# A change to a kernel

A Trainium2 kernel in raw Bass for eight cores. Each change is traced through the code before it is run; then its result is given, and at the end why.

## The inputs

From the reference program:

~~~python
kernel_name = 'mk_adj_resnorm_d2_adj_256_128d64'
~~~

The reference program's inputs, by name, type and shape, before any split over the cores:

~~~text
x: float32 [8, 2048, 256]
adj: int32 [2048, 2048]
L0_gnn_Wq: float32 [256, 256]
L0_gnn_bq: float32 [256]
L0_gnn_Wk: float32 [256, 256]
L0_gnn_bk: float32 [256]
L0_gnn_Wv: float32 [256, 256]
L0_gnn_bv: float32 [256]
L0_gnn_Wo: float32 [256, 256]
L0_gnn_bo: float32 [256]
L0_gnn_gamma: float32 [256]
L0_gnn_beta: float32 [256]
L1_gnn_W: float32 [256, 256]
L1_gnn_a: float32 [4, 128]
~~~

## The kernel

This version passes the check below. Parts that the changes do not touch are left out, as marked.

~~~python
from contextlib import ExitStack
import concourse.bass as bass
from concourse import mybir
ALU = mybir.AluOpType
ACT = mybir.ActivationFunctionType
AX = mybir.AxisListType
F32 = mybir.dt.float32
F16 = mybir.dt.float16
BF16 = mybir.dt.bfloat16
I32 = mybir.dt.int32
CORES = 8
P = 128
N, F = 2048, 256
H, D = 4, 64
CHUNK = 256
NC = N // CHUNK
NT = N // P
GROUP = 512
NG = N // GROUP
GT = GROUP // P
FT = F // P
DV = D + 1
DX = 2 * DV
HALF = N // 2
HT = HALF // P
CLIP = 80.0
# ... lines 27 to 33 stand in the diff
CTX_LAG, DEN_LAG, ADD_LAG = 4, 4, 5
# ... lines 35 to 42 stand in the diff
def adds_until(k):
# ... lines 44 to 61 stand in the diff
def side_jobs():
    jobs = [(("V", 0, 0), 0, 1), (("V", 0, 1), 1, 1)]
    for tg in range(1, NG):
        for i, job in enumerate((("K", tg, 0), ("K", tg, 1), ("V", tg, 0), ("V", tg, 1))):
# ... lines 66 to 92 stand in the diff
SIDE = 6
PASSES = ([(0, 0, HT), (1, 0, HT), (0, HT, HT), (1, HT, HT), (2, 0, HT), (3, 0, HT), (2, HT, HT)] +
          [(H - 1, t, GT) for t in range(HT, NT, GT)])
# ... lines 96 to 108 stand in the diff
QK = [job for job in PROJECTIONS if job[0] != "V"]
TURNS = [job for job in ORDER if job[0] in ("T1", "T2")]
def build(nc, xT, x, adjT, WqT, WkT, WvT, WoT, bq, bk, bv, bo, gamma, beta, W1, a1, out):
    with ExitStack() as ctx:
        def sb(name, shape, dt):
            return ctx.enter_context(nc.sbuf_tensor(name, shape, dt))
        def sem(name):
            return ctx.enter_context(nc.semaphore(name))
        edge = sb("edge", [P, NT, N], BF16)
        clip_hi = sb("clip_hi", [P, 2, 2, GROUP], BF16)
        adj_in = sb("adj_in", [P, 2, 2, GROUP], I32)
        xt_wh = sb("xt_wh", [P, NT * H * DV], F32)
        xk = sb("xk", [P, 2, GT, F], F32)
# ... lines 122 to 128 left out
        consts = sb("consts", [P, 3], F32)
# ... lines 130 to 138 left out
        shift = sb("shift", [P, HT], F32)
# ... lines 140 to 154 stand in the diff
        gat_x = sb("gat_x", [P, H, NT], F32)
        gat_y = sb("gat_y", [P, H, NT], F32)
        gat_c = sb("gat_c", [P, H, NT], F32)
        gat_den = sb("gat_den", [P, HT], F32)
        gat_rden = sb("gat_rden", [P, HT], F32)
# ... lines 160 to 166 stand in the diff
            at = 0
# ... lines 168 to 183 left out
        turned = w_t[:, 1:3, :, :].rearrange("p w t f -> p (w t f)").rearrange("p (f n) -> p f n", f=FT)
        wh = xt_wh[:, :].rearrange("p (t h d) -> p t h d", t=NT, h=H)
        x1_all = xt_wh[:, 0:NT * F].rearrange("p (t f) -> p t f", f=F)
        w_hi = place["w_hi"].bitcast(BF16).rearrange("p (h t d) -> p h t d", h=H, t=NT)
        w_lo = place["w_lo"].bitcast(F16).rearrange("p (h t d) -> p h t d", h=H, t=NT)
        step_bufs = place["steps"].bitcast(BF16).rearrange("p (u n) -> p u n", u=4)
# ... lines 190 to 199 stand in the diff
        a_bc = adj_in[:, :, :, :].bitcast(F32).rearrange("p s j n -> p s (j n)")
        ps = ctx.enter_context(nc.psum_tensor("ps", [P, 8, 512], F32))
# ... lines 202 to 210 left out
        s_adj = [sem(f"adj_loaded{i}") for i in range(2)]
# ... lines 212 to 218 stand in the diff
        s_lo_v = sem("probs_low_by_vector")
# ... lines 220 to 224 left out
        s_fill = sem("side_filled")
# ... lines 226 to 235 left out
        s_tt = sem("turned_copied")
# ... lines 237 to 240 left out
        s_lnf = sem("first_norm_factors")
# ... lines 242 to 244 left out
        s_ln2 = sem("second_norm_factors")
        s_x1 = sem("x1_made")
        s_x1s = sem("x1_stored")
        s_ab = sem("ab_copied")
        s_ar = sem("a_rows_made")
        s_as = sem("a_rows_stored")
        s_whc = sem("wh_copied")
        s_wh1 = sem("wh_ones_set")
        s_gv = sem("gat_vector")
        s_xy = sem("gat_exps")
# ... lines 255 to 263 stand in the diff
        s_g = sem("g_made")
        s_n = sem("n_made")
        s_o1 = sem("ctx1_filled")
# ... lines 267 to 270 left out
        s_elu = sem("elu_made")
# ... lines 272 to 278 stand in the diff
            return SIDE + JOB[job] % 2
# ... lines 280 to 285 left out
        def used(job):
# ... lines 287 to 289 left out
            return {"V": (s_vl, 2 * g + i + 1), "bias": (s_bias, 1),
                    "T1": (s_tt, TURNS.index(job) + 1 if job in TURNS else 0),
                    "T2": (s_tt, TURNS.index(job) + 1 if job in TURNS else 0),
                    "Wo": (s_rs, 2 * g + i + 1), "Wh": (s_whc, 2 * g + i + 1),
# ... lines 294 to 303 stand in the diff
            def load_adj(s):
                g, c = divmod(s, NC)
                if s >= 2:
                    sp.wait_ge(s_edge, s - 1)
                src = adjT[c * CHUNK:(c + 1) * CHUNK, g * GROUP:(g + 1) * GROUP].rearrange("(j p) n -> p j n", p=P)
                sp.dma_start(adj_in[:, s % 2, :, :], src).then_inc(s_adj[s % 2], DMA)
# ... lines 310 to 336 left out
            def store_x1(g):
                sp.wait_ge(s_x1, g + 1)
                dst = x1_dram[g * GROUP:(g + 1) * GROUP, :].rearrange("(t p) f -> p t f", p=P)
                sp.dma_start(dst, xk[:, g % 2, :, :]).then_inc(s_x1s, DMA)
# ... lines 341 to 360 left out
            for s in range(STEPS):
# ... lines 362 to 367 left out
                if g == 0 and c == 7:
                    for p in range(FT):
                        stack_q(1, p)
# ... lines 371 to 381 stand in the diff
                if i >= 2:
# ... lines 383 to 392 stand in the diff
            store_a(NG - 1)
            sp.wait_ge(s_as, DMA * NG)
            for i in range(EARLY, LOADS):
# ... lines 396 to 402 stand in the diff
                sp.wait_ge(s_res, i + 1)
                sp.dma_start(o[:, GT * i:GT * i + GT, :], x1_all[:, GT * i:GT * i + GT, :]).then_inc(s_out, DMA)
            for i, done in ((0, (s_resv, 1)), (2, (s_res, NG))):
                sp.wait_ge(*done)
                two = slice(GT * (NG - 1) + i, GT * (NG - 1) + i + 2)
                sp.dma_start(o[:, two, :], x1_all[:, two, :]).then_inc(s_out, DMA)
            sp.wait_ge(s_out, DMA * (NG + 1))
        @block.gpsimd
        def _(pool):
# ... lines 412 to 419 left out
            nc.gpsimd.affine_select(out=ident[:, :], in_=ident[:, :], compare_op=ALU.not_equal, fill=1.0,
# ... lines 421 to 428 stand in the diff
                                        ALU.subtract).then_inc(s_lo_p, 1)
# ... lines 430 to 433 left out
            def add_biases(g, i):
                if g == 0:
                    pool.wait_ge(s_bias, 1)
                pool.wait_ge(s_xk[g % 2], DMA * (g // 2 + 1))
                add_to_x(g, bias_all, i).then_inc(s_xb, 1)
            def add_beta(g, i):
                if g == 0:
                    pool.wait_ge(s_diff, 1)
                pool.wait_ge(s_rs, 2 * g + i + 1)
                add_to_x(g, beta_all, i).then_inc(s_beta, 1)
            def norm_out(g, part, i):
                z = ctx0[:, g % 2, 2 * i:2 * i + 2, :]
                if part == 0:
                    pool.wait_ge(s_ln1, 2 * g + i + 1)
                    nc.gpsimd.tensor_tensor(z, z, gamma_all[:, :].unsqueeze(1).to_broadcast([P, 2, F]),
                                            ALU.mult).then_inc(s_gam, 1)
                else:
                    pool.wait_ge(s_gam, 2 * g + i + 1)
                    pool.wait_ge(s_beta, 2 * g + i + 1)
                    nc.gpsimd.tensor_tensor(z, z, xk[:, g % 2, 2 * i:2 * i + 2, :], ALU.add).then_inc(s_z, 1)
# ... lines 454 to 465 left out
            def ones_of_wh(g):
                pool.wait_ge(s_fill, JOB["Wh", g, 0] + 1)
                nc.gpsimd.memset(wh[:, GT * g:GT * g + GT, :, D:DV].rearrange("p t h d -> p (t h) d"),
                                 1.0).then_inc(s_wh1, 1)
            for k in range(UNITS):
# ... lines 471 to 528 stand in the diff
            pool.wait_ge(s_res, 1)
            norm_factors(GT, s_ln3)
# ... lines 531 to 533 left out
        def _(pe):
# ... lines 535 to 664 left out
            for k in range(UNITS):
                scores0(k)
                if k in PIECE_AT:
                    if PIECE_AT[k][0][0] == "K":
                        pe.wait_ge(s_xt[PIECE_AT[k][0][1]], DMA)
                    side(*PIECE_AT[k])
                if k >= CTX_LAG:
# ... lines 672 to 685 stand in the diff
                if not both:
# ... lines 687 to 693 stand in the diff
                    tok = slice(t * P, t * P + P)
                    for i, w in enumerate((w_hi, w_lo)):
# ... lines 696 to 699 left out
                    rest = edge[:, jt, (t0 + t) * P:(t0 + t + 1) * P] if both else n_bufs[:, made % 4, tok]
                    for w in (w_hi, w_lo):
# ... lines 702 to 730 stand in the diff
                act.wait_ge(s_fill, JOB[job] + 1)
                return ps[:, bank_of(job), :]
# ... lines 733 to 759 left out
            def side(job):
                use = {"Q": high, "K": high, "V": high, "T1": copy_turned, "T2": copy_turned, "Wh": copy_wh,
                       "AT": copy_a}.get(job[0])
                if use:
                    use(job)
            def exp0(k):
# ... lines 766 to 783 stand in the diff
                        last.then_inc(s_x1, 1)
# ... lines 785 to 805 left out
            for k in range(UNITS):
                exp0(k)
                if k >= DEN_LAG:
# ... lines 809 to 846 stand in the diff
                if p >= 4:
                    act.wait_ge(s_elu, p - 3)
                nc.scalar.activation(elu_e[:, p % 4, 0:n, :], ctx1[:, t0:t0 + n, h * D:h * D + D],
                                     ACT.Exp).then_inc(s_ee, 1)
            def result(t):
                act.wait_ge(s_ln3, max(t // GT, 1))
                done = nc.scalar.activation(x1_all[:, t, :], ctx1[:, t, :], ACT.Identity,
                                            scale=rstd[:, t % HT:t % HT + 1], bias=shift[:, t % HT:t % HT + 1])
                if t % GT == GT - 1:
# ... lines 856 to 910 stand in the diff
                    result(jt - NT + GT)
# ... lines 912 to 917 left out
        def _(dve):
            steps = 0
            def did(instruction):
                nonlocal steps
                steps += 1
                return instruction.then_inc(s_dve, 1)
            def settled(but=0):
                dve.wait_ge(s_dve, steps - but)
            def filled(job):
                dve.wait_ge(s_fill, JOB[job] + 1)
                return ps[:, bank_of(job), :]
# ... lines 929 to 945 left out
            def finish_bias(job):
                o = filled(job)
                nc.vector.scalar_tensor_tensor(out=bias_all[:, :], in0=o[:, 0:F], scalar=float(NC),
                                               in1=bias_all[:, :], op0=ALU.mult, op1=ALU.add).then_inc(s_bias, 1)
                dve.wait_ge(s_bias, 1)
                nc.vector.tensor_tensor(beta_all[:, :], beta_all[:, :], bias_all[:, :],
                                        ALU.subtract).then_inc(s_diff, 1)
# ... lines 953 to 960 stand in the diff
                s = part // 2
# ... lines 962 to 976 left out
            def resid(job):
                kind, g, i = job
                o = filled(job)
                dve.wait_ge(s_xb, 2 * g + i + 1)
                two = slice(2 * i, 2 * i + 2)
                nc.vector.tensor_tensor(ctx0[:, g % 2, two, :], o.rearrange("p (t f) -> p t f", t=2),
                                        xk[:, g % 2, two, :], ALU.add).then_inc(s_rs, 1)
# ... lines 984 to 991 left out
            def copy_ab(job):
                g = job[1]
                o = filled(job)
                if g >= 1:
                    dve.wait_ge(s_fill, JOB["AT", g - 1, 0] + 1)
                by_part = o[:, 0:GT * 2 * H].rearrange("p (t s h) -> p s h t", s=2, h=H)
                for s in range(2):
                    nc.vector.tensor_copy(ab[:, s, :, GT * g:GT * g + GT], by_part[:, s, :, :])
                nc.vector.tensor_copy(a_group[:, :].rearrange("p (h t) -> p h t", h=H),
                                      by_part[:, 0, :, :]).then_inc(s_ab, 1)
            def greatest(part, kind, ready, tiles):
                if part == 0:
                    dve.wait_ge(s_ab, tiles.stop // GT)
                    nc.vector.tensor_reduce(gat_max[:, :], ab[:, 1, :, tiles], AX.X, ALU.max).then_inc(ready, 1)
                else:
                    o = filled((kind, 0, 0))
                    nc.vector.tensor_reduce(gat_max4[:, :], o[0:H, 0:P], AX.X, ALU.max).then_inc(ready, 1)
                    dve.wait_ge(ready, 2)
                    nc.vector.tensor_scalar(gat_diag[:, :], ident[0:H, 0:H], gat_max4[:, 0:1], None,
# ... lines 1011 to 1049 stand in the diff
                    dve.wait_ge(s_beta, 2 * g + i + 1)
# ... lines 1051 to 1077 stand in the diff
                                               scalar=-CLIP, in1=clip_hi[:, (g * NC + c) % 2, :, :],
                                               op0=ALU.max, op1=ALU.min).then_inc(s_cl, 1)
# ... lines 1080 to 1090 left out
            def add0(k):
# ... lines 1092 to 1095 left out
                acc = ctx0[:, g % 2, :, h * D:h * D + D]
# ... lines 1097 to 1117 stand in the diff
                made = narrow_before(m)
                there = edge[:, jt, t0 * P:(t0 + n) * P]
                dve.wait_ge(s_st, m + 1)
                if m >= 4:
                    dve.wait_ge(s_o1, m - 3)
# ... lines 1123 to 1190 left out
            for k in range(UNITS):
# ... lines 1192 to 1199 left out
                if k >= DEN_LAG:
                    invert0(k - DEN_LAG)
# ... lines 1202 to 1207 stand in the diff
                if 19 <= k < 23:
# ... lines 1209 to 1211 left out
            for k in range(UNITS, UNITS + ADD_LAG):
                add0(k - ADD_LAG)
                if k - DEN_LAG < UNITS:
                    invert0(k - DEN_LAG)
# ... lines 1216 to 1244 stand in the diff
            top = gat_b[:, :].unsqueeze(2).to_broadcast([P, H, NT])
# ... lines 1246 to 1262 stand in the diff
            elu(LAST)
# ... lines 1264 to 1294 left out
~~~

## The check

Each version is built for the chip and then run in the instruction-level simulator with its race detector on. The run must end, and the outputs must be finite and agree with the reference within bounds. A version can fail by a data race, a semaphore race, a deadlock, NaN or inf, wrong values, a read of memory that it has not written, or a refusal by the build. The simulator fills memory that was never written with NaN and refuses most reads of bytes that still belong to an earlier tile.

## Change 1, to the kernel above

~~~diff
--- before.py
+++ after.py
@@ -27,7 +27,6 @@
 EPS = 1e-5
 SHIFT0 = 5.84
 SHIFT1 = 8.3177661667
-STEP = float(2 ** 30)
 UNITS = NG * NC * H
 PER_G = NC * H
 STEPS = NG * NC
@@ -35,8 +34,8 @@
 PROBS, LOWS = 5, 4
 LOW_EVERY = 8
 SLOTS = 3
-PIECES = 2 * H
 PT = NT // 2
+KNOWN = GT * (NG - 1)
 DMA = 16
 def unit(k):
     return k // PER_G, k % PER_G // H, k % H
@@ -44,18 +43,22 @@
     g, c, h = unit(k)
     return g * (PER_G - H) + ((c - 1) * H + h + 1 if c else 0)
 def low_by_vector(k):
-    return k % LOW_EVERY == LOW_EVERY - 1 or k == UNITS - 1
+    return k % LOW_EVERY == LOW_EVERY - 1 or k == UNITS - 3
+def bound_by_scalar(s):
+    return s % 2 == 1
+def bounds(s):
+    by_scalar = sum(bound_by_scalar(i) for i in range(s + 1))
+    return by_scalar, s + 1 - by_scalar
 def lows(k):
     by_vector = sum(low_by_vector(i) for i in range(k + 1))
     return by_vector, k + 1 - by_vector
 def piece(p, jt):
-    if p < EARLY and jt < PT:
-        return p
-    h = PASSES[p][0]
-    return W_PIECES.index((h, jt // PT, h))
+    return next((r for r, (h, t, n) in enumerate(PIECES) if (PASSES[p][0], jt) == (h, t)), None)
 def wide(p, jt):
+    if p < EARLY and jt < KNOWN:
+        return jt < GT or jt % 2 == 0
     if p < H:
-        return jt % 2 == 0 or p < EARLY and jt < PT
+        return jt % 2 == 0
     return p >= LAST - 1 or jt % 2 == 0 or jt in (5, 11)
 def narrow_before(m):
     return sum(not wide(p, jt) for p, jt in SEQ[:m])
@@ -66,27 +69,21 @@
             jobs.append((job, 8 * (tg - 1) + 2 + 2 * i, 2))
     jobs += [(("bias", 0, 0), 26, 1), (("Q", 1, 0), 27, 2), (("Q", 1, 1), 29, 2)]
     for g in range(1, NG):
-        at = [(("T1", g - 1, 0), 6, 1), (("T1", g - 1, 1), 7, 1), (("Wo", g - 1, 0), 9, 2), (("Wo", g - 1, 1), 11, 2)]
+        at = [(("T1", g - 1, 0), 6, 1), (("T1", g - 1, 1), 7, 1), (("Wo", g - 1, 0), 9, 1), (("Wo", g - 1, 1), 10, 1),
+              (("T2", g - 1, 0), 26, 1), (("T2", g - 1, 1), 27, 1), (("AB", g - 1, 0), 29, 2)]
         if g >= 2:
-            at += [(("T2", g - 2, 0), 4, 1), (("T2", g - 2, 1), 5, 1), (("AB", g - 2, 0), 13, 2),
-                   (("AT", g - 2, 0), 16, 1)]
+            at += [(("AT", g - 2, 0), 2, 1), (("Wh", g - 2, 0), 12, 3), (("Wh", g - 2, 1), 15, 3)]
         if g + 1 < NG:
             at += [(("Q", g + 1, 0), 18, 4), (("Q", g + 1, 1), 22, 4)]
-        if g >= 2:
-            first, n = (26, 2) if g + 1 < NG else (18, 4)
-            at += [(("Wh", g - 2, 0), first, n), (("Wh", g - 2, 1), first + n, n)]
-        if g + 1 == NG:
-            at += [(("early max", 0, 0), 27, 1), (("early max", 1, 0), 31, 1)]
         jobs += [(job, PER_G * g + u, n) for job, u, n in sorted(at, key=lambda a: a[1])]
     return jobs
 FIRST_JOBS = [("Q", 0, 0), ("K", 0, 0), ("Q", 0, 1), ("K", 0, 1)]
 SIDE_JOBS = side_jobs()
-DRAIN_JOBS = [("T2", NG - 2, 0), ("T2", NG - 2, 1)]
-NORM_JOBS = [("T1", NG - 1, 0), ("T1", NG - 1, 1), ("Wo", NG - 1, 0), ("Wo", NG - 1, 1)]
-FILL_JOBS = [("AB", NG - 2, 0), ("Wh", NG - 2, 0), ("Wh", NG - 2, 1), ("AT", NG - 2, 0)]
-LAST_JOBS = [("T2", NG - 1, 0), ("T2", NG - 1, 1), ("AB", NG - 1, 0), ("max", 0, 0), ("max", 1, 0),
-             ("Wh", NG - 1, 0), ("Wh", NG - 1, 1), ("AT", NG - 1, 0)]
-ORDER = FIRST_JOBS + [job for job, _, _ in SIDE_JOBS] + DRAIN_JOBS + NORM_JOBS + FILL_JOBS + LAST_JOBS
+LAST_JOBS = [("early max", 0, 0), ("early max", 1, 0), ("AT", NG - 2, 0), ("T1", NG - 1, 0), ("T1", NG - 1, 1),
+             ("Wo", NG - 1, 0), ("Wo", NG - 1, 1), ("Wh", NG - 2, 0), ("Wh", NG - 2, 1), ("T2", NG - 1, 0),
+             ("T2", NG - 1, 1), ("AB", NG - 1, 0), ("max", 0, 0), ("max", 1, 0), ("Wh", NG - 1, 0), ("Wh", NG - 1, 1),
+             ("AT", NG - 1, 0)]
+ORDER = FIRST_JOBS + [job for job, _, _ in SIDE_JOBS] + LAST_JOBS
 JOB = {job: i for i, job in enumerate(ORDER)}
 PIECE_AT = {u + i: (job, i, n) for job, u, n in SIDE_JOBS for i in range(n)}
 ENDED_AT = {u + n - 1: job for job, u, n in SIDE_JOBS}
@@ -96,13 +93,22 @@
 LAST = len(PASSES) - 1
 LOADS = LAST
 EARLY = 2
-SEQ = ([(p, jt) for p in range(EARLY) for jt in range(PT)] + [(p, jt) for p in range(EARLY) for jt in range(PT, NT)] +
-       [(p, jt) for p in range(EARLY, len(PASSES)) for jt in range(NT)])
+FITTED = 4
+def tiles_of(p, jts):
+    return [(p, jt) for jt in jts]
+SEQ = (tiles_of(0, range(KNOWN)) + tiles_of(1, range(KNOWN)) +
+       tiles_of(0, range(KNOWN, NT)) + tiles_of(1, range(KNOWN, NT)) +
+       tiles_of(2, range(KNOWN)) + tiles_of(3, range(GT)) + tiles_of(2, range(KNOWN, NT)) +
+       tiles_of(3, range(GT, KNOWN)) + tiles_of(4, range(GT)) + tiles_of(3, range(KNOWN, NT)) +
+       tiles_of(4, range(GT, NT)) + [(p, jt) for p in range(5, len(PASSES)) for jt in range(NT)])
 M_AT = {tile: m for m, tile in enumerate(SEQ)}
 SCALE_AT = {M_AT[p, NT - 1] + 4: p for p in range(LAST)}
-W_PIECES = [(0, 0, 2), (1, 0, 3), (0, 1, 0), (1, 1, 1), (0, 0, 0), (1, 0, 1), (2, 0, 2), (2, 1, 2), (3, 0, 3), (3, 1, 3)]
-BY_VECTOR = (2, 3)
-W_HIGH_AT = {19 + 8 * i: 4 + i for i in range(len(W_PIECES) - 4)}
+PIECES = [(0, 0, PT), (0, PT, GT), (1, 0, PT), (1, PT, GT), (0, KNOWN, GT), (1, KNOWN, GT),
+          (2, 0, PT), (2, PT, PT), (3, 0, PT), (3, PT, PT)]
+BY_VECTOR = (0,)
+EARLY_PIECES = 4
+W_HIGH_AT = {3: 0, 7: 1, 9: 2, 13: 3, 18: 4, 19: 5, 29: 6, 37: 7, 45: 8, 53: 9}
+FIT_AT = {20: 0, 27: 1, 47: 2, 63: 3}
 ELU_AT = {(4, 5): 0, (4, 9): 1, (4, 13): 2, (5, 6): 3, (5, 12): 4, (6, 6): 5, (7, 9): 6, (8, 9): 7}
 PROJECTED = ("Q", "K", "V")
 PROJECTIONS = [job for job in ORDER if job[0] in PROJECTED]
@@ -140,15 +146,14 @@
         ab = sb("ab", [P, 2, H, NT], F32)
         a_group = sb("a_group", [P, H * GT], F32)
         a_rows = sb("a_rows", [H * GT, P], F32)
-        b_step = sb("b_step", [P, H, NT], F32)
         gat_max = sb("gat_max", [P, H], F32)
         gat_max4 = sb("gat_max4", [H, 1], F32)
         gat_diag = sb("gat_diag", [H, H], F32)
         gat_b = sb("gat_b", [P, H], F32)
         gat_b0 = sb("gat_b0", [P, H], F32)
-        gat_nd0 = sb("gat_nd0", [P, H, PT], F32)
-        gat_x0 = sb("gat_x0", [P, H, PT], F32)
-        gat_y0 = sb("gat_y0", [P, H, PT], F32)
+        gat_nd0 = sb("gat_nd0", [P, H, KNOWN], F32)
+        gat_x0 = sb("gat_x0", [P, H, KNOWN], F32)
+        gat_y0 = sb("gat_y0", [P, H, KNOWN], F32)
         gat_less = sb("gat_less", [P, H], F32)
         gat_fit = sb("gat_fit", [P, 2, H], F32)
         gat_nd = sb("gat_nd", [P, H, NT], F32)
@@ -160,7 +165,7 @@
         sizes = {"q16": 4096, "k16": 4096, "v_hi": NC * H * DV, "v_lo": NC * H * D, "probs": PROBS * 1024, "low": LOWS * 512,
                  "parts": 1024, "ctx": 2048}
         sizes1 = {"w_hi": H * NT * DX // 2, "w_lo": H * NT * DX // 2, "steps": 2 * HALF, "g": 2 * HALF, "n": 2 * HALF,
-                  "ctx1": NT * F, "prod_b": PT * DX}
+                  "ctx1": NT * F, "prods": 2 * PT * DX}
         room = sb("room", [P, max(sum(sizes.values()), sum(sizes1.values()))], F32)
         place = {}
         for layer in (sizes, sizes1):
@@ -190,10 +195,7 @@
         g_bufs = place["g"].bitcast(BF16).rearrange("p (u n) -> p u n", u=4)
         n_bufs = place["n"].bitcast(BF16).rearrange("p (u n) -> p u n", u=4)
         ctx1 = place["ctx1"].rearrange("p (t f) -> p t f", f=F)
-        prod_b = place["prod_b"]
-        prod_a = xk[:, :, :, :].rearrange("p s t f -> p (s t f)")[:, 0:PT * DX]
-        prod_0 = xt_wh[:, GT * (NG - 2) * H * DV:GT * (NG - 1) * H * DV].rearrange("p (t d) -> p t d", d=DX)
-        prods = [b.rearrange("p (t d) -> p t d", d=DX) for b in (prod_a, prod_b)]
+        prods = place["prods"].rearrange("p (u t d) -> p u t d", u=2, t=PT)
         elu_e = w_t[:, :, :, :].rearrange("p w t f -> p (w t f)").rearrange("p (u t d) -> p u t d", u=4, t=HT)
         gat_s = clip_hi[:, :, :, :].rearrange("p s j n -> p (s j n)").bitcast(F32)[:, 0:HT * DV].rearrange(
             "p (t d) -> p t d", d=DV)
@@ -212,7 +214,8 @@
         s_setup = sem("pool_setup")
         s_const = sem("consts_set")
         s_edge = sem("edge_made")
-        s_ch = sem("clip_hi_made")
+        s_ch = sem("clip_hi_made_by_vector")
+        s_ch_a = sem("clip_hi_made_by_scalar")
         s_s0 = sem("scores_filled")
         s_cl = sem("scores_clipped")
         s_e0 = sem("probs_made")
@@ -255,9 +258,11 @@
         s_ge = sem("early_gat_vector")
         s_xy0 = sem("early_gat_exps")
         s_y0 = sem("early_y_made")
+        s_gy = sem("gat_y_negated")
         s_fit = sem("early_sums_fitted")
         s_abc = [sem(f"a_broadcast{i}") for i in range(2)]
-        s_pr = sem("products_made")
+        s_pr = sem("products_made_by_pool")
+        s_pr_v = sem("products_made_by_vector")
         s_wh = sem("w_high_made")
         s_wlo = sem("w_low_made")
         s_st = sem("steps_made")
@@ -272,7 +277,6 @@
         s_ln3 = sem("last_norm_factors")
         s_res = sem("result_made")
         s_resv = sem("last_result_made")
-        s_bst = sem("b_steps_made")
         s_out = sem("out_stored")
         s_dve = sem("vector_steps")
         def bank_of(job):
@@ -294,10 +298,13 @@
                     "AB": (s_ab, g + 1), "AT": (s_ar, g + 1), "max": (s_gv, 2 * g + 2),
                     "early max": (s_ge, 2 * g + 2)}[kind]
         def prod(r):
-            return prod_0 if r < EARLY else prods[r % 2]
+            return prods[:, r % 2, 0:PIECES[r][2], :]
         def piece_tiles(r):
-            h, kh, place_h = W_PIECES[r]
-            return slice(PT * kh, PT * kh + PT), h, place_h
+            h, t, n = PIECES[r]
+            return slice(t, t + n), n, h
+        def products_made(r):
+            by_vector = sum(i in BY_VECTOR for i in range(r + 1))
+            return (s_pr_v, 2 * by_vector) if r in BY_VECTOR else (s_pr, 2 * (r + 1 - by_vector))
         block = ctx.enter_context(nc.Block())
         @block.sync
         def _(sp):
@@ -371,11 +378,11 @@
                 if 1 <= g < NG - 1 and c >= 6:
                     stack_q(g + 1, c - 6)
                 if g >= 2 and c == 0:
-                    store_x1(g - 2)
-                if g >= 2 and c == 1:
                     load_x(g)
-                if g >= 2 and c == 5:
+                if g >= 2 and c == 3:
                     store_a(g - 2)
+                if g >= 1 and c == 7:
+                    store_x1(g - 1)
             def load_a(i):
                 h, t0, _ = PASSES[i]
                 half = t0 // HT
@@ -383,10 +390,9 @@
                     sp.wait_ge(s_st, M_AT[i - 2, NT - 1] + 1)
                 src = a_dram[2 * half:2 * half + 2, h, :].partition_broadcast(P)
                 sp.dma_start(a_bc[:, i % 2, :].rearrange("p (g n) -> p g n", g=2), src).then_inc(s_abc[i % 2], DMA)
-            store_x1(NG - 2)
-            sp.wait_ge(s_edge, STEPS)
             sp.wait_ge(s_as, DMA * 2)
             for i in range(EARLY):
+                sp.wait_ge(s_edge, STEPS - 1 + i)
                 load_a(i)
             store_a(NG - 2)
             store_x1(NG - 1)
@@ -396,7 +402,7 @@
                 load_a(i)
                 if i == 4:
                     sp.wait_ge(s_x1s, DMA * NG)
-                    sp.wait_ge(s_pr, 2 * len(W_PIECES))
+                    sp.wait_ge(*products_made(len(PIECES) - 1))
                     sp.dma_start(x1_all, x1_dram.rearrange("(t p) f -> p t f", p=P)).then_inc(s_x1l, DMA)
             o = out.rearrange("(t p) f -> p t f", p=P)
             for i in range(NG - 1):
@@ -421,8 +427,6 @@
                                     base=0, pattern=[[-1, P]], channel_multiplier=1).then_inc(s_const, 1)
             def low0(k):
                 pool.wait_ge(s_e0, k + 1)
-                if k % H == 1 and k // H + 1 < STEPS:
-                    pool.wait_ge(s_ch, k // H + 2)
                 if k >= LOWS:
                     pool.wait_ge(s_o0, k - LOWS + 1)
                 nc.gpsimd.tensor_tensor(probs_lo[:, k % LOWS, :, :], probs[:, k % PROBS, :, :], probs_hi[:, k % PROBS, :, :],
@@ -471,58 +475,53 @@
                 g, u = divmod(k, PER_G)
                 if not low_by_vector(k):
                     low0(k)
-                if u in (30, 31) and g < NG - 1:
-                    add_biases(g, u - 30)
-                if g >= 1 and u in (15, 27):
-                    if u == 15 and g >= 2:
+                if u in (26, 28):
+                    add_biases(g, u // 2 - 13)
+                if g >= 1 and u in (12, 21):
+                    if u == 12 and g >= 2:
                         pool.wait_ge(s_x1, g - 1)
-                    norm_factors(GT, s_lnf if u == 15 else s_ln2)
-                if g >= 1 and u in (13, 16):
-                    add_beta(g - 1, u // 3 - 4)
-                if g >= 1 and u in (20, 21, 22, 23):
-                    norm_out(g - 1, u // 2 - 10, u % 2)
-                if g >= 2 and u == (30 if g + 1 < NG else 22):
+                    norm_factors(GT, s_lnf if u == 12 else s_ln2)
+                if g >= 1 and u in (13, 14):
+                    add_beta(g - 1, u - 13)
+                if g >= 1 and u in (15, 16, 17, 18):
+                    norm_out(g - 1, (u - 15) // 2, (u - 15) % 2)
+                if g >= 2 and u == 19:
                     ones_of_wh(g - 2)
-            for i in range(2):
-                add_biases(NG - 1, i)
             def products(r):
-                tiles, h, _ = piece_tiles(r)
-                if r == 0:
-                    pool.wait_ge(s_wh1, NG // 2)
-                    pool.wait_ge(s_whc, NG)
-                    pool.wait_ge(s_fill, JOB["Wh", NG - 3, 1] + 1)
-                    pool.wait_ge(s_xy0, 2)
+                tiles, n, h = piece_tiles(r)
+                if tiles.stop > PT:
+                    pool.wait_ge(s_whc, 2 * (NG if tiles.stop > KNOWN else NG - 1))
+                    pool.wait_ge(s_wh1, NG if tiles.stop > KNOWN else NG - 1)
+                if r < EARLY_PIECES:
                     pool.wait_ge(s_y0, 1)
-                elif r == 1:
-                    pool.wait_ge(s_wlo, 1)
                 else:
-                    pool.wait_ge(s_wlo, max(r - 1, BY_VECTOR[-1] + 1))
-                for i, f in enumerate((gat_x0, gat_y0) if r < EARLY else (gat_x, gat_y)):
+                    pool.wait_ge(s_gy, 1)
+                for i, f in enumerate((gat_x0, gat_y0) if r < EARLY_PIECES else (gat_x, gat_y)):
                     nc.gpsimd.tensor_tensor(prod(r)[:, :, i * DV:(i + 1) * DV], wh[:, tiles, h, :],
-                                            f[:, h, tiles].unsqueeze(2).to_broadcast([P, PT, DV]),
+                                            f[:, h, tiles].unsqueeze(2).to_broadcast([P, n, DV]),
                                             ALU.mult).then_inc(s_pr, 1)
             def products_low(r):
-                tiles, _, place_h = piece_tiles(r)
+                tiles, n, h = piece_tiles(r)
                 pool.wait_ge(s_wh, r + 1)
-                nc.gpsimd.tensor_tensor(w_lo[:, place_h, tiles, :], prod(r), w_hi[:, place_h, tiles, :],
+                nc.gpsimd.tensor_tensor(w_lo[:, h, tiles, :], prod(r), w_hi[:, h, tiles, :],
                                         ALU.subtract).then_inc(s_wlo, 1)
-            pool.wait_ge(s_xy0, 2)
-            nc.gpsimd.tensor_scalar(gat_y0[:, :, :], gat_y0[:, :, :], -1.0, 0.0, ALU.mult, ALU.add).then_inc(s_y0, 1)
-            for r in range(len(W_PIECES)):
-                if r not in BY_VECTOR:
-                    products(r)
-                    products_low(r)
-                if r == 1:
-                    norm_factors(GT, s_ln2)
-                if r == 0:
-                    for i in range(2):
-                        add_beta(NG - 1, i)
-                    pool.wait_ge(s_x1, NG - 1)
-                    norm_factors(GT, s_lnf)
-                if r == 1:
-                    pool.wait_ge(s_wlo, EARLY)
-                    ones_of_wh(NG - 2)
-                    ones_of_wh(NG - 1)
+            def whole(r):
+                products(r)
+                products_low(r)
+            products_low(0)
+            for i in range(2):
+                add_beta(NG - 1, i)
+            pool.wait_ge(s_x1, NG - 1)
+            norm_factors(GT, s_lnf)
+            ones_of_wh(NG - 2)
+            whole(1)
+            products(2)
+            norm_factors(GT, s_ln2)
+            products_low(2)
+            whole(3)
+            ones_of_wh(NG - 1)
+            for r in range(EARLY_PIECES, len(PIECES)):
+                whole(r)
             pool.wait_ge(s_x1l, DMA)
             nc.gpsimd.tensor_scalar(x1_all, x1_all, 1.0, -1.0, ALU.mult, ALU.add).then_inc(s_x1m, 1)
             norm_factors(HT, s_ln3)
@@ -672,14 +671,15 @@
                     context0(k - CTX_LAG)
             for k in range(UNITS - CTX_LAG, UNITS):
                 context0(k)
+                if k < UNITS - 1:
+                    side(LAST_JOBS[k - UNITS + CTX_LAG])
             def sums1(m):
                 p, jt = SEQ[m]
                 _, t0, n = PASSES[p]
+                h, made = PASSES[p][0], narrow_before(m)
+                both = wide(p, jt)
                 r = piece(p, jt)
-                h = W_PIECES[r][2]
-                made = narrow_before(m)
-                both = wide(p, jt)
-                if jt % PT == 0:
+                if r is not None:
                     pe.wait_ge(s_wh, r + 1)
                     pe.wait_ge(s_wlo, r + 1)
                 pe.wait_ge(s_g, m + 1)
@@ -687,7 +687,7 @@
                     pe.wait_ge(s_n, made + 1)
                 if jt == 0 and p >= 2:
                     pe.wait_ge(s_c1, p - 1)
-                if jt == PT and p < EARLY:
+                if jt == KNOWN and p < FITTED:
                     pe.wait_ge(s_fit, p + 1)
                 for t in range(n):
                     o = ps[:, 3 * (p % 2) + t // SLOTS, t % SLOTS * DX:(t % SLOTS + 1) * DX]
@@ -702,29 +702,32 @@
                         last = nc.tensor.matmul(o[:, DV:DX], rest, w[:, h, jt, DV:DX],
                                                 start=False, stop=False, skip_group_check=True)
                 last.then_inc(s_o1, 1)
-            for job in DRAIN_JOBS + NORM_JOBS:
-                side(job)
-            for m in range(4):
-                sums1(m)
-            for job in FILL_JOBS:
-                side(job)
-            for m in range(4, 6):
-                sums1(m)
-            for job in LAST_JOBS[:3]:
-                side(job)
-            sums1(6)
-            sums1(7)
+            def sums(m0, m1):
+                for m in range(m0, m1):
+                    sums1(m)
+            for f in range(FT):
+                side(("T1", NG - 1, f))
+            for i in range(2):
+                side(("Wo", NG - 1, i))
+            sums(0, 2)
+            side(("Wh", NG - 2, 0))
+            sums(2, 3)
+            side(("Wh", NG - 2, 1))
+            sums(3, 10)
+            for f in range(FT):
+                side(("T2", NG - 1, f))
+            sums(10, 12)
+            side(("AB", NG - 1, 0))
+            sums(12, 13)
             side(("max", 0, 0))
-            sums1(8)
+            sums(13, 14)
             side(("max", 1, 0))
-            sums1(9)
-            for job in LAST_JOBS[5:7]:
-                side(job)
-            for m in range(10, EARLY * PT):
-                sums1(m)
+            side(("Wh", NG - 1, 0))
+            sums(14, 15)
+            side(("Wh", NG - 1, 1))
+            sums(15, 18)
             side(("AT", NG - 1, 0))
-            for m in range(EARLY * PT, len(SEQ)):
-                sums1(m)
+            sums(18, len(SEQ))
         @block.scalar
         def _(act):
             def filled(job):
@@ -766,18 +769,24 @@
                 act.wait_ge(s_cl, k + 1)
                 nc.scalar.activation(probs[:, k % PROBS, :, :], probs[:, k % PROBS, :, :], ACT.Exp, scale=0.125,
                                      bias=consts[:, 0:1]).then_inc(s_e0, 1)
+            def make_clip(s):
+                g, c = divmod(s, NC)
+                act.wait_ge(s_edge, s + 1)
+                act.wait_ge(s_cl, H * (s - 1))
+                nc.scalar.activation(clip_hi[:, s % 2, :, :], edge[:, 2 * c:2 * c + 2, g * GROUP:(g + 1) * GROUP],
+                                     ACT.Identity, scale=-2 * CLIP, bias=consts[:, 2:3]).then_inc(s_ch_a, 1)
             def apply_norm(g, second, t):
                 act.wait_ge(s_ln2 if second else s_lnf, g + 1)
                 z = ctx0[:, g % 2, t, :]
                 return nc.scalar.activation(xk[:, g % 2, t, :] if second else z, z, ACT.Identity,
                                             scale=rstd[:, t:t + 1], bias=shift[:, t:t + 1])
             def post(g, u):
-                if u in (19, 20):
-                    i = u - 19
+                if u in (14, 15):
+                    i = u - 14
                     apply_norm(g, False, 2 * i)
                     apply_norm(g, False, 2 * i + 1).then_inc(s_ln1, 1)
-                if u in (31, 32):
-                    i = u - 31
+                if u in (23, 24):
+                    i = u - 23
                     apply_norm(g, True, 2 * i)
                     last = apply_norm(g, True, 2 * i + 1)
                     if i == 1:
@@ -809,38 +818,37 @@
                     scale0(k - DEN_LAG)
                 if k in ENDED_AT:
                     side(ENDED_AT[k])
+                if k % H == 2 and k // H + 1 < STEPS and bound_by_scalar(k // H + 1):
+                    make_clip(k // H + 1)
                 if k >= PER_G:
                     post(k // PER_G - 1, k % PER_G)
-                if k >= 2 * PER_G:
-                    post(k // PER_G - 2, k % PER_G + PER_G)
             for k in range(UNITS - DEN_LAG, UNITS):
                 scale0(k)
-                if k == UNITS - DEN_LAG + 1:
-                    post(NG - 2, PER_G)
                 if k == UNITS - 2:
                     act.wait_ge(s_ge, 5)
                     for exps, by in ((gat_x0, -1.0), (gat_y0, -0.2)):
                         nc.scalar.activation(exps[:, :, :], gat_nd0[:, :, :], ACT.Exp, scale=by,
                                              bias=consts[:, 1:2]).then_inc(s_xy0, 1)
-            for job in DRAIN_JOBS:
-                side(job)
+                    side(("AT", NG - 2, 0))
+            for f in range(FT):
+                side(("T1", NG - 1, f))
             def w_high(r):
-                tiles, _, place_h = piece_tiles(r)
-                act.wait_ge(s_pr, 2 * r + 2)
-                if r >= EARLY and place_h >= H - EARLY:
-                    act.wait_ge(s_o1, EARLY * PT)
-                nc.scalar.activation(w_hi[:, place_h, tiles, :], prod(r), ACT.Copy).then_inc(s_wh, 1)
+                tiles, _, h = piece_tiles(r)
+                act.wait_ge(*products_made(r))
+                nc.scalar.activation(w_hi[:, h, tiles, :], prod(r), ACT.Copy).then_inc(s_wh, 1)
             def step(m):
                 p, jt = SEQ[m]
                 h, t0, n = PASSES[p]
                 i = min(p, LOADS - 1)
+                if jt == KNOWN and p < EARLY:
+                    act.wait_ge(s_ab, NG)
                 if jt == 0:
                     act.wait_ge(s_abc[i % 2], DMA * (i // 2 + 1))
                 if m >= 4:
                     act.wait_ge(s_g, m - 3)
                 at = t0 % HT * P
-                nc.scalar.activation(step_bufs[:, m % 4, 0:n * P], a_bc[:, i % 2, at:at + n * P], ACT.Relu, scale=STEP,
-                                     bias=b_step[:, h, jt:jt + 1]).then_inc(s_st, 1)
+                nc.scalar.activation(step_bufs[:, m % 4, 0:n * P], a_bc[:, i % 2, at:at + n * P], ACT.Relu,
+                                     bias=ab[:, 1, h, jt:jt + 1]).then_inc(s_st, 1)
             def elu_exp(p):
                 h, t0, n = PASSES[p]
                 act.wait_ge(s_c1, p + 1)
@@ -856,55 +864,38 @@
                     done.then_inc(s_res, 1)
             def fit(p):
                 h = PASSES[p][0]
-                act.wait_ge(s_o1, (p + 1) * PT)
+                act.wait_ge(s_o1, M_AT[p, KNOWN - 1] + 1)
                 act.wait_ge(s_xy, 5)
                 for k0, k1, ns in ((0, 2, SLOTS), (2, 3, HT - 2 * SLOTS)):
-                    o = ps[:, 3 * p + k0:3 * p + k1, 0:ns * DX].rearrange("p k (s d) -> p k s d", d=DX)
+                    o = ps[:, 3 * (p % 2) + k0:3 * (p % 2) + k1, 0:ns * DX].rearrange("p k (s d) -> p k s d", d=DX)
                     for i in range(2):
                         part = o[:, :, :, i * DV:(i + 1) * DV]
                         last = nc.scalar.activation(part, part, ACT.Copy, scale=gat_fit[:, i, h:h + 1])
                 last.then_inc(s_fit, 1)
-            act.wait_ge(s_bst, 1)
+            def exponentials():
+                act.wait_ge(s_gv, 7)
+                nc.scalar.activation(gat_x[:, :, :], gat_nd[:, :, :], ACT.Exp, scale=-1.0,
+                                     bias=consts[:, 1:2]).then_inc(s_xy, 1)
+                nc.scalar.activation(gat_y[:, :, :], gat_nd[:, :, :], ACT.Exp, scale=-0.2,
+                                     bias=consts[:, 1:2]).then_inc(s_xy, 1)
+                nc.scalar.activation(gat_c[:, :, :], gat_c[:, :, :], ACT.Exp, scale=-0.8).then_inc(s_xy, 1)
+                for i, by in enumerate((1.0, 0.2)):
+                    nc.scalar.activation(gat_fit[:, i, :], gat_less[:, :], ACT.Exp, scale=by).then_inc(s_xy, 1)
+            side_after = {3: [("Wh", NG - 2, 0)], 4: [("Wh", NG - 2, 1)], 11: [("T2", NG - 1, 0), ("T2", NG - 1, 1)],
+                          16: [("Wh", NG - 1, 0)], 17: [("Wh", NG - 1, 1)], 21: [("AT", NG - 1, 0)]}
+            act.wait_ge(s_ab, NG - 1)
             act.wait_ge(s_o0, UNITS)
-            w_high(0)
-            for m in range(6):
-                step(m)
-            w_high(1)
-            act.wait_ge(s_wlo, EARLY)
-            for job in FILL_JOBS:
-                side(job)
-            for m in range(6, 9):
-                step(m)
-            for job in LAST_JOBS[:LAST_JOBS.index(("AB", NG - 1, 0))]:
-                side(job)
-            for m in range(9, 13):
-                step(m)
-            act.wait_ge(s_gv, 7)
-            nc.scalar.activation(gat_x[:, :, :], gat_nd[:, :, :], ACT.Exp, scale=-1.0,
-                                 bias=consts[:, 1:2]).then_inc(s_xy, 1)
-            nc.scalar.activation(gat_y[:, :, :], gat_nd[:, :, :], ACT.Exp, scale=-0.2,
-                                 bias=consts[:, 1:2]).then_inc(s_xy, 1)
-            nc.scalar.activation(gat_c[:, :, :], gat_c[:, :, :], ACT.Exp, scale=-0.8).then_inc(s_xy, 1)
-            for i, by in enumerate((1.0, 0.2)):
-                nc.scalar.activation(gat_fit[:, i, :], gat_less[:, :], ACT.Exp, scale=by).then_inc(s_xy, 1)
-            side(("Wh", NG - 1, 0))
-            side(("Wh", NG - 1, 1))
-            act.wait_ge(s_bst, 2)
-            step(13)
-            step(14)
-            w_high(2)
-            fit(0)
-            step(15)
-            w_high(3)
-            for m in range(16, len(SEQ)):
+            for m in range(len(SEQ)):
                 p, jt = SEQ[m]
                 step(m)
-                if m == 21:
-                    side(("AT", NG - 1, 0))
-                if m == 18:
-                    fit(1)
+                if m == 15:
+                    exponentials()
+                for job in side_after.get(m, ()):
+                    side(job)
                 if m in W_HIGH_AT:
                     w_high(W_HIGH_AT[m])
+                if m in FIT_AT:
+                    fit(FIT_AT[m])
                 if (p, jt - 1) in ELU_AT:
                     elu_exp(ELU_AT[p, jt - 1])
                 if p == LAST - 1 and jt >= NT - GT:
@@ -953,8 +944,6 @@
             def make_clip(s):
                 g, c = divmod(s, NC)
                 dve.wait_ge(s_edge, s + 1)
-                if s >= 2:
-                    dve.wait_ge(s_cl, H * (s - 1))
                 nc.vector.tensor_scalar(clip_hi[:, s % 2, :, :], edge[:, 2 * c:2 * c + 2, g * GROUP:(g + 1) * GROUP],
                                         -2 * CLIP, -CLIP, ALU.mult, ALU.add).then_inc(s_ch, 1)
             def make_wa(part):
@@ -1011,39 +1000,38 @@
                                             ALU.mult).then_inc(ready, 1)
             def post(g, u, j):
                 z = ctx0[:, g % 2, :, :]
-                if u in (11, 13) and j == 2:
-                    resid(("Wo", g, u // 2 - 5))
-                if u in (12, 14) and j == 2:
-                    i = u // 2 - 6
+                if u in (10, 11) and j == 2:
+                    resid(("Wo", g, u - 10))
+                if u in (11, 12) and j == 2:
+                    i = u - 11
                     dve.wait_ge(s_rs, 2 * g + i + 1)
                     statistics(z, (2 * i, 2 * i + 1), 2 * i)
-                if u in (25, 26) and j == 2:
-                    i = u - 25
+                if u in (19, 21) and j == 2:
+                    i = u // 2 - 9
                     dve.wait_ge(s_z, 2 * g + i + 1)
                     statistics(z, (2 * i, 2 * i + 1), 2 * i)
-                if u in (15, 27) and j == 0:
+                if u in (12, 21) and j == 2:
                     spread(GT)
-                if u == PER_G + 14 and j == 2:
+                if u == PER_G - 1 and j == 2:
                     copy_ab(("AB", g, 0))
-                if g == NG - 3 and j == 2 and u in (PER_G + 16, PER_G + 28):
-                    greatest(u == PER_G + 28, "early max", s_ge, slice(0, PT))
+                    if g == NG - 2:
+                        greatest(0, "early max", s_ge, slice(0, KNOWN))
             def post_last():
                 g = NG - 1
                 z = ctx0[:, g % 2, :, :]
                 for i in range(2):
-                    mask1(i)
                     resid(("Wo", g, i))
                     dve.wait_ge(s_rs, 2 * g + i + 1)
                     statistics(z, (2 * i, 2 * i + 1), 2 * i)
-                for m in range(2, 4):
-                    mask1(m)
+                    mask1(i)
                 dve.wait_ge(s_x1, g)
                 spread(GT)
+                masks(2, 3)
                 dve.wait_ge(s_mv, 2 * g + 1)
                 for t in range(GT):
                     did(nc.vector.scalar_tensor_tensor(out=z[:, t, :], in0=z[:, t, :], scalar=mv[:, t, 0:1],
                                                        in1=gamma_all[:, :], op0=ALU.subtract, op1=ALU.mult))
-                copy_ab(("AB", NG - 2, 0))
+                masks(3, 6)
                 settled()
                 dve.wait_ge(s_lnf, NG)
                 for i in range(2):
@@ -1051,27 +1039,32 @@
                     for t in (2 * i, 2 * i + 1):
                         did(nc.vector.scalar_tensor_tensor(out=z[:, t, :], in0=z[:, t, :], scalar=rstd[:, t:t + 1],
                                                            in1=xk[:, g % 2, t, :], op0=ALU.mult, op1=ALU.add))
+                    masks(6 + i, 7 + i)
                 settled()
                 statistics(z, range(GT))
                 spread(GT)
-                for m in range(4, 6):
-                    mask1(m)
+                masks(8, 11)
                 dve.wait_ge(s_ln2, NG)
                 for t in range(GT):
                     last = nc.vector.tensor_scalar(xk[:, g % 2, t, :], z[:, t, :], mv[:, t, 0:1],
                                                    rstd[:, t:t + 1], ALU.subtract, ALU.mult)
                 last.then_inc(s_x1, 1)
+            def masks(m0, m1):
+                for m in range(m0, m1):
+                    mask1(m)
             def beside0(k, j):
                 g, u = divmod(k, PER_G)
                 if g >= 1:
                     post(g - 1, u, j)
-                if g >= 2:
-                    post(g - 2, PER_G + u, j)
             def clip0(k):
                 g, c, h = unit(k)
                 dve.wait_ge(s_s0, k + 1)
                 if h == 0:
-                    dve.wait_ge(s_ch, g * NC + c + 1)
+                    by_scalar, by_vector = bounds(g * NC + c)
+                    if bound_by_scalar(g * NC + c):
+                        dve.wait_ge(s_ch_a, by_scalar)
+                    else:
+                        dve.wait_ge(s_ch, by_vector)
                 if k >= PROBS:
                     dve.wait_ge(s_o0, k - PROBS + 1)
                 nc.vector.scalar_tensor_tensor(out=probs[:, k % PROBS, :, :], in0=ps[:, 2 * (k % 2):2 * (k % 2) + 2, :],
@@ -1097,21 +1090,11 @@
                 o = ps[:, 4 + k % 2, 0:GT * DV].rearrange("p (t d) -> p t d", d=DV)[:, :, 0:D]
                 nc.vector.tensor_tensor(acc, o, acc, ALU.add).then_inc(s_add, 1)
             def products(r):
-                tiles, h, _ = piece_tiles(r)
-                dve.wait_ge(s_wlo, EARLY)
-                dve.wait_ge(s_wh1, NG)
-                dve.wait_ge(s_whc, 2 * NG)
-                dve.wait_ge(s_x1s, DMA * NG)
-                dve.wait_ge(s_fill, JOB["T2", NG - 1, 1] + 1)
-                for i, f in enumerate((gat_x, gat_y)):
+                tiles, n, h = piece_tiles(r)
+                for i, f in enumerate((gat_x0, gat_y0)):
                     nc.vector.tensor_tensor(prod(r)[:, :, i * DV:(i + 1) * DV], wh[:, tiles, h, :],
-                                            f[:, h, tiles].unsqueeze(2).to_broadcast([P, PT, DV]),
-                                            ALU.mult).then_inc(s_pr, 1)
-            def products_low(r):
-                tiles, _, place_h = piece_tiles(r)
-                dve.wait_ge(s_wh, r + 1)
-                nc.vector.tensor_tensor(w_lo[:, place_h, tiles, :], prod(r), w_hi[:, place_h, tiles, :],
-                                        ALU.subtract).then_inc(s_wlo, 1)
+                                            f[:, h, tiles].unsqueeze(2).to_broadcast([P, n, DV]),
+                                            ALU.mult).then_inc(s_pr_v, 1)
             def mask1(m):
                 p, jt = SEQ[m]
                 _, t0, n = PASSES[p]
@@ -1202,6 +1185,7 @@
                 beside0(k, 2)
                 if k % H == 1 and s < STEPS:
                     make_edge(s)
+                if k % H == 2 and s < STEPS and not bound_by_scalar(s):
                     make_clip(s)
                 if ENDED_AT.get(k - 1) in PROJECTIONS:
                     low(ENDED_AT[k - 1])
@@ -1216,29 +1200,26 @@
                 if k == UNITS:
                     low0(UNITS - 1)
                 if k == UNITS + 1:
+                    greatest(1, "early max", s_ge, slice(0, KNOWN))
+                if k == UNITS + 2:
                     o = filled(("early max", 1, 0))
                     nc.vector.tensor_copy(gat_b0[:, :], o[:, 0:H]).then_inc(s_ge, 1)
                     dve.wait_ge(s_ge, 4)
-                    nc.vector.tensor_tensor(gat_nd0[:, :, :], gat_b0[:, :].unsqueeze(2).to_broadcast([P, H, PT]),
-                                            ab[:, 1, :, 0:PT], ALU.subtract).then_inc(s_ge, 1)
-            early = GT * (NG - 2)
-            dve.wait_ge(s_ab, NG - 2)
-            nc.vector.tensor_scalar(b_step[:, :, 0:early], ab[:, 1, :, 0:early], STEP, None,
-                                    ALU.mult).then_inc(s_bst, 1)
-            for f in range(FT):
-                o = filled(("T1", NG - 1, f))
-                dve.wait_ge(s_tt, TURNS.index(("T1", NG - 1, f)))
-                nc.vector.tensor_copy(turned[:, f, :], o).then_inc(s_tt, 1)
+                    nc.vector.tensor_tensor(gat_nd0[:, :, :], gat_b0[:, :].unsqueeze(2).to_broadcast([P, H, KNOWN]),
+                                            ab[:, 1, :, 0:KNOWN], ALU.subtract).then_inc(s_ge, 1)
+            dve.wait_ge(s_xy0, 2)
+            nc.vector.tensor_scalar(gat_y0[:, :, :], gat_y0[:, :, :], -1.0, None, ALU.mult).then_inc(s_y0, 1)
+            dve.wait_ge(s_wh1, NG - 2)
+            dve.wait_ge(s_whc, 2 * (NG - 2))
+            dve.wait_ge(s_y0, 1)
+            products(0)
             post_last()
-            for m in range(6, 10):
-                mask1(m)
+            masks(11, 13)
             copy_ab(("AB", NG - 1, 0))
             greatest(0, "max", s_gv, slice(0, NT))
-            nc.vector.tensor_scalar(b_step[:, :, early:], ab[:, 1, :, early:], STEP, None,
-                                    ALU.mult).then_inc(s_bst, 1)
+            masks(13, 14)
             greatest(1, "max", s_gv, slice(0, NT))
-            mask1(10)
-            mask1(11)
+            masks(14, 15)
             o = filled(("max", 1, 0))
             nc.vector.tensor_copy(gat_b[:, :], o[:, 0:H]).then_inc(s_gv, 1)
             dve.wait_ge(s_gv, 4)
@@ -1246,17 +1227,12 @@
             nc.vector.tensor_tensor(gat_nd[:, :, :], top, ab[:, 1, :, :], ALU.subtract).then_inc(s_gv, 1)
             nc.vector.tensor_tensor(gat_c[:, :, :], top, ab[:, 0, :, :], ALU.add).then_inc(s_gv, 1)
             nc.vector.tensor_tensor(gat_less[:, :], gat_b0[:, :], gat_b[:, :], ALU.subtract).then_inc(s_gv, 1)
+            masks(15, 16)
             dve.wait_ge(s_xy, 3)
-            did(nc.vector.tensor_scalar(gat_y[:, :, :], gat_y[:, :, :], -1.0, None, ALU.mult))
+            nc.vector.tensor_scalar(gat_y[:, :, :], gat_y[:, :, :], -1.0, None, ALU.mult).then_inc(s_gy, 1)
             did(nc.vector.tensor_scalar(gat_c[:, :, :], gat_c[:, :, :], 1.0, None, ALU.min))
             settled()
-            mask1(12)
-            for i, r in enumerate(BY_VECTOR):
-                products(r)
-                for m in range(13 + 2 * i, min(15 + 2 * i, EARLY * PT)):
-                    mask1(m)
-                products_low(r)
-            for m in range(EARLY * PT, len(SEQ)):
+            for m in range(16, len(SEQ)):
                 mask1(m)
                 beside1(m)
             scale1(LAST)
~~~

### Trace

1. The diff, in order.
- STEP and the old meaning of PIECES go; KNOWN = 4*3 = 12. `low_by_vector` adds unit 125. `bound_by_scalar`/`bounds` split clip_hi between two engines.
- `piece`, `wide`, side-job times, LAST_JOBS, SEQ, PIECES, W_HIGH_AT and FIT_AT are rewritten.
- b_step goes; gat_nd0/x0/y0 grow to 12 tiles; `prods` moves wholly into room.
- Semaphores s_ch_a, s_gy and s_pr_v are new; s_bst goes.
- SP moves store_x1, load_x, store_a and the waits before load_a.
- Pool loses its s_ch wait, shifts its norm steps and gets a new tail. PE gets a new tail. ScalarE gets `make_clip`, new post times, `side_after` and one loop over SEQ. VectorE gets new post times, `masks` and `products(0)`.

2. clip_hi. Odd s is slot 1, written only by ScalarE under `act.wait_ge(s_edge, s + 1)` and `act.wait_ge(s_cl, H * (s - 1))`. For s=1 the clip wait is 0; for s=3 it is 8, so units 4..7 (step 1) have been read; for s=31 it is 120. Even s is slot 0, written by VectorE, whose own clip0 calls are the readers. VectorE issues `make_edge(s)` after the older clip0 reads, its queue is strict FIFO by the Trainium skill's PSUM page, and its `make_clip` waits for that increment with `dve.wait_ge(s_edge, s + 1)`, so the write follows the older reads. clip0 at h==0 waits on `s_ch_a` or `s_ch`: bounds(0) = (0,1), bounds(1) = (1,1), bounds(31) = (16,16). The counts agree. The bias `consts[:, 2:3]` must hold -CLIP; the lines that set consts are left out, so its value is not decided here.

3. Low parts. Units 7, 15, ..., 127 plus 125 are VectorE's. The tail still has `if k == UNITS: low0(UNITS-1)`, and 127 % 8 = 7, so 127 stays with VectorE. The pool skips 125 by the same predicate. VectorE's call inside the loop is left out.

4. Norm steps at group g. VectorE does resid at u=10,11, statistics at 11,12 and spread at 12; pool norm_factors is at 12; ScalarE applies at 14,15. Pool `norm_out(g - 1, (u - 15) // 2, (u - 15) % 2)` gives (0,0),(0,1),(1,0),(1,1) at 15..18, matching the signature (part, i). Statistics at 19 and 21 use i = 9-9 = 0 and 10-9 = 1. Second factors come at 21, x1 at 23,24, T2 at 26,27, AB at 29,30, and copy_ab at 31. Each consumer trails its producer.

5. Room. First layer: 4096+4096+2080+2048+5120+2048+1024+2048 = 22560 floats. Second layer: 4160+4160+2048+2048+2048+4096+2080 = 20640. No growth. If laid end to end, prods covers 18560..20640, over low, parts and the first 128 floats of ctx slot 0. Group 3 uses ctx slot 1, and slot 0 is finished after x1(2). VectorE's `products(0)` follows its add0(127), which consumes the last context product; the wait lines inside add0 are left out.

6. x1_all is reloaded over wh after `sp.wait_ge(*products_made(len(PIECES) - 1))`, which is (s_pr, 2*(10-1)) = 18. Piece 0 is VectorE's, and the pool's `products_low(0)` waits for s_wh 1 before any pool product, so the reload also follows it.

7. PE job order at the end. While the last four contexts run, `side(LAST_JOBS[k - UNITS + CTX_LAG])` issues entries 0, 1 and 2: early max 0, early max 1, AT(2). The tail then issues T1, T1, Wo, Wo, Wh(2,0), Wh(2,1), T2, T2, AB, max 0, max 1, Wh(3,0), Wh(3,1), AT(3). This equals LAST_JOBS from index 3 on, so s_fill numbers and bank parity agree.

8. The new ScalarE tail against the new PE tail. Does each engine reach what the other waits for? PE, after T1 and Wo:
 - `sums(0, 2)`
 - `side(("Wh", NG - 2, 0))`
 
 SEQ[0] is (0, 0) and PASSES[0] is (0, 0, 8). `piece(0, 0)` looks for head 0 starting at tile 0, and PIECES[0] = (0, 0, 8), so r = 0. sums1(0) therefore executes `pe.wait_ge(s_wh, r + 1)`, that is s_wh >= 1, before any of its matmuls.

9. Who raises s_wh? Only `w_high(r)` on ScalarE: `.then_inc(s_wh, 1)`. W_HIGH_AT begins `{3: 0, 7: 1, ...}`, so w_high(0) is in trip m=3. That trip reads, in order: `step(m)`; `for job in side_after.get(m, ()): side(job)`; then `if m in W_HIGH_AT: w_high(W_HIGH_AT[m])`. And side_after[3] is `[("Wh", NG - 2, 0)]`. Steps 0..3 need no s_g, so the trip is reached; the Wh copy stands before w_high(0).

10. Does that copy wait for PE? `side` maps "Wh" to copy_wh, whose body is left out. It has to take its operand from the job's PSUM bank, and ScalarE's helper `filled` is `act.wait_ge(s_fill, JOB[job] + 1)`. The earlier schedule fits this too: w_high(0) and w_high(1) came before the Wh copies, and PE ran sums 0..3 before filling them.

11. The cycle: ScalarE waits at m=3 for s_fill to count Wh(2,0). PE raises that count only after sums1(0) and sums1(1). sums1(0) waits for s_wh 1, which stands behind ScalarE's wait. PE's queue lets only weight loads move ahead; by the Trainium skill's tensor engine page MATMULs start in program order, and the s_wh wait precedes the fill. ScalarE is strict FIFO. Could another job's fill satisfy the count? s_fill is cumulative, and the later jobs all lie behind the same sums.

12. Others stall behind it: pool's `products_low(0)` waits for s_wh 1, and VectorE's post_last halts once it needs pool's beta and norm factors. Neither can raise s_wh or s_fill.

13. Weighing. The consts column is undecided. Clip sharing, the norm steps, job order and prods hold on the printed lines. The ScalarE/PE cycle at m=3 is met on every schedule and stops the run before any output is stored. The forecast is a deadlock.

Verdict before the run: it deadlocks (chance of passing: 4 in 100).

### Result

The version deadlocked.

~~~text
DeadlockException: Deadlock detected!
simulate(): machine quiescent with 20 timeline(s) still parked — deadlock:
  core 0 I-11732: parked on SemWait { wait: SyncWait { sync_type: semaphore, id: 127, ant_name: Some("side_filled"), wait_mode: sem_ge_imm, wait_value: Some(60), wait_reg: None }, receive_overhead_ns: 8 }
  core 0 I-13611: parked on SemWait { wait: SyncWait { sync_type: semaphore, id: 170, ant_name: Some("steps_made"), wait_mode: sem_ge_imm, wait_value: Some(5), wait_reg: None }, receive_overhead_ns: 11 }
  core 0 I-235: parked on SemWait { wait: SyncWait { sync_type: semaphore, id: 150, ant_name: Some("x1_made"), wait_mode: sem_ge_imm, wait_value: Some(4), wait_reg: None }, receive_overhead_ns: 0 }
[cut]
~~~

## Trying a fix

Steps 9 to 11 found this. `side_filled` at 60 is `JOB["Wh", 2, 0] + 1`, the copy in trip m=3, ahead of `w_high(0)`. `steps_made` at 5 is likely `mask1(4)` on VectorE, and `x1_made` at 4 is `store_x1(3)`. The repair must raise `s_wh` before that copy.

~~~diff
--- before.py
+++ after.py
@@ -891,8 +891,8 @@
                 if m == 15:
                     exponentials()
+                if m in W_HIGH_AT:
+                    w_high(W_HIGH_AT[m])
                 for job in side_after.get(m, ()):
                     side(job)
-                if m in W_HIGH_AT:
-                    w_high(W_HIGH_AT[m])
                 if m in FIT_AT:
                     fit(FIT_AT[m])
~~~

`w_high(0)` needs only `s_pr_v` at 2, which VectorE raises before `post_last`. Then `s_wh` and the pool's `s_wlo` release sums 0 and 1, and the Wh fill follows. Trip 3 is the only key shared by `W_HIGH_AT` and `side_after`, so no other order changes. The later waits, followed to the fits, close no cycle on the printed lines. The value in `consts[:, 2:3]` and a race that the deadlock hid remain the risks. Chance of passing: 72 in 100.

The patched version passed the check.

The run confirms that the deadlock is gone and that nothing behind it fails this check; the patched version was not run on a chip. The patch cures the fault: `s_wh` is now raised before the copy that PE fills later. It adds no wait and drops no part of the change. In trip 3 alone the Wh copy now also stands behind the wait for `s_pr_v`. The try says that the repair must raise `s_wh` before that copy, which is too strong: filling Wh(2,0) on PE ahead of `sums(0, 2)` would break this cycle as well.

## Why change 1 failed

The deciding rule comes from the code: two in-order streams each waited for an increment placed behind the other's wait. Before the change a plain `w_high(0)` call stood ahead of the first steps on ScalarE, with `FILL_JOBS` behind it there and behind sums 0 to 3 on PE, so no copy that PE fills behind a sum stood ahead of `w_high(0)`. A chip would hang too, since the Trainium skill's page on debugging hangs lists unsatisfiable semaphore waits as a cause. The failing version was not run on one.

The trace in hindsight. The forecast was right, and steps 8 to 11 decided it. Step 12 is false where it says "VectorE's post_last halts once it needs pool's beta and norm factors": `masks(3, 6)` comes before `dve.wait_ge(s_lnf, NG)`, and `mask1(4)` already waits for a fifth step while ScalarE has made only four. Step 10 rested on the left-out body of copy_wh, and the count of 60 in the message settles it: the pool's own wait for 60, in `ones_of_wh(2)`, stands behind `products_low(0)` and cannot be reached. Step 5 left add0's waits open and step 2 left the value in `consts[:, 2:3]` open. The patched version keeps both lines, so neither fails this check.

To carry over. When helper jobs and producer steps are rescheduled on two engines, list for the trips concerned which wait precedes which increment on each queue, and check that no operand the consumer waits for is produced behind a job that the consumer fills only afterwards.
